# A change to a kernel

A Trainium2 kernel in raw Bass. Each change is traced through the code before it is run; then its result is given, and at the end why.

## The inputs

The reference program's inputs, by name, type and shape:

~~~text
x: float32 [8, 100, 512]
ctx_2048: float32 [8, 361, 512]
g_xattn: float32 [1]
g_ffn: float32 [1]
L0_xattn_Wq: float32 [512, 512]
L0_xattn_bq: float32 [512]
L0_xattn_Wkv: float32 [512, 1024]
L0_xattn_bkv: float32 [1024]
L0_xattn_Wp: float32 [512, 512]
L0_xattn_bp: float32 [512]
L0_ffn_Wg: float32 [16, 512]
L0_ffn_W1: float32 [16, 352, 512]
L0_ffn_W3: float32 [16, 352, 512]
L0_ffn_W2: float32 [16, 512, 352]
L0_ffn_Ws1: float32 [704, 512]
L0_ffn_Ws3: float32 [704, 512]
L0_ffn_Ws2: float32 [512, 704]
~~~

## The kernel

This version passes the check below. Parts that the changes do not touch are left out, as marked.

~~~python
import math
from contextlib import ExitStack
import concourse.bass as bass
from concourse import mybir
def gated_xattn_moe_kernel(
    nc: bass.Bass,
    x: bass.AP,
    ctx_t: bass.AP,
    g_xattn: bass.AP,
    g_ffn: bass.AP,
    wq: bass.AP,
    bq: bass.AP,
    wkv: bass.AP,
    bkv: bass.AP,
    wp: bass.AP,
    bp: bass.AP,
    wg_t: bass.AP,
    w_up: bass.AP,
    w_down: bass.AP,
    out: bass.AP,
):
    f32, bf16, i16 = mybir.dt.float32, mybir.dt.bfloat16, mybir.dt.int16
    u8, u16 = mybir.dt.uint8, mybir.dt.uint16
    ALU, ACT, AX = mybir.AluOpType, mybir.ActivationFunctionType, mybir.AxisListType
    P = 128
    NTOK, D = x.shape
    DC = D // P
    NKEY = ctx_t.shape[2]
    H, HD = 16, 32
    HG = P // HD
    NG = H // HG
    T = (NTOK + P - 1) // P
    TAIL = NTOK - (T - 1) * P
    KT = (NKEY + P - 1) // P
    KPAD = KT * P
    PAIRS = NKEY // 2
    PC = (PAIRS + P - 1) // P
    PPAD = PC * P
    VPAD = 2 * PPAD
    E = wg_t.shape[2]
    EX = w_up.shape[0]
    INTER = w_up.shape[2] // (2 * DC)
    IC = w_down.shape[2] // D
    IW = [min(P, INTER - P * c) for c in range(IC)]
    EG, TOPG, TOPK = 4, 2, 4
    SHARED = EX - E
    MAXT = (NTOK * TOPK - E) // P + E + 1
    MINT = NTOK * TOPK // P
    SU = SHARED * T
    PRE = 9
    POST = SU - PRE
    def shared_step(u):
        if u < PRE - T:
            return 0, u
        return (1, u - (PRE - T)) if u < PRE else (0, u - T)
    ADDED = [0, 4, 10, 16, 4 * T]
    POS_STEP = 3
    POS, TOT = 0, T * E
    LN_EPS = 1e-5
    QSCALE = 1.0 / math.sqrt(HD)
    LOG255 = math.log(255.0)
    BANK = 512
    NB = 3
    BLOCK_W = [PAIRS // NB + (1 if i < PAIRS % NB else 0) for i in range(NB)]
    BLOCK_A = [sum(BLOCK_W[:i]) for i in range(NB)]
    MAX_SPANS, MAX_BANK = [[(0, 0), (1, 0)], [(0, 1)], [(0, 2), (1, 1)], [(1, 2)]], [0, 2]
    EXP_SPANS, EXP_BANK = [[(0, i), (1, i)] for i in range(NB)], [3, 5]
    NM, NE, OUT_BANK = len(MAX_SPANS), len(EXP_SPANS), 7
    ctx = ExitStack()
    with ctx:
        def sb(name, shape, dt):
            return ctx.enter_context(nc.sbuf_tensor(name, shape, dt))
        def sem(name):
            return ctx.enter_context(nc.semaphore(name))
        key_parts = nc.dram_tensor("key_parts", [KPAD, H * P], bf16, kind="Internal").ap()
        expert_in = nc.dram_tensor("expert_in", [(MAXT + 1) * P, D], f32, kind="Internal").ap()
        expert_out = nc.dram_tensor("expert_out", [(MAXT + 1) * P, D], f32, kind="Internal").ap()
        ZEROED = [(expert_in, a) for a in range(MAXT + 1)]
        ZEROED += [(expert_out, a) for a in range(MINT, MAXT + 1)]
        arena_a = sb("arena_a", [P, DC * KPAD + 3 * DC * D], f32)
        arena_b = sb("arena_b", [P, 4608], f32)
        x_sb = sb("x_sb", [P, T, D], f32)
        bias_rows = sb("bias_rows", [P, 3, D], f32)
        bv_col = sb("bv_col", [P, NG], f32)
        xt = sb("xt", [P, T * D], f32)
        q_t = sb("q_t", [P, H, T * P], bf16)
        v_q = sb("v_q", [P, 2 * PC, D], bf16)
# ... lines 88 to 92 left out
        ident = sb("ident", [P, P], f32)
# ... lines 94 to 145 left out
        before = sb("before", [P, E, E], f32)
        before_g = sb("before_g", [P, EG, EG], f32)
        ps = ctx.enter_context(nc.psum_tensor("ps", [P, 8, BANK], f32))
# ... lines 149 to 151 left out
        def bf_view(a, cols):
            return arena_a[:, a:a + cols // 2].bitcast(bf16)
# ... lines 154 to 157 left out
        NK = len(k_t)
# ... lines 159 to 161 left out
        def p_room(words):
            at[0] += words
            return arena_a[:, at[0] - words:at[0]]
        p_u8 = [p_room(PPAD // 2).bitcast(u8) for _ in range(NP8)]
        pt_u8 = [p_room(PPAD // 2).bitcast(u8) for _ in range(NT8)]
        p_t = [p_room(PPAD).bitcast(bf16).rearrange("p (c q) -> p c q", q=P) for _ in range(NPT)]
        UPC, DNC = 2 * DC * INTER, IC * D
        SLOT = UPC + DNC
        RING = 3
        def slot_for(n):
            return 0 if n == 0 else 1 + (n - 1) % RING
        x_rows = xt[:, 0:2 * D].rearrange("p (b d) -> p b d", b=2)
        xe_t = xt[:, 2 * D:4 * D].rearrange("p (b k q) -> p b k q", b=2, k=DC)
        y_rows = xt[:, 4 * D:6 * D].rearrange("p (b d) -> p b d", b=2)
        xn = arena_b[:, 0:T * D].rearrange("p (t d) -> p t d", t=T)
        v_f = arena_b[:, 0:KPAD]
        v_i = arena_b[:, KPAD:KPAD + PPAD].bitcast(i16).rearrange("p (j i) -> p j i", j=2)
        v_b = arena_b[:, KPAD:KPAD + PPAD].bitcast(bf16)
        v_fs = [v_f, xt[:, 0:KPAD]]
        x_t = xt[:, :].rearrange("p (k q) -> p k q", k=DC)
        attn = xt[:, :].rearrange("p (t d) -> p t d", t=T)
        zero_tile = xt[:, KPAD:KPAD + D]
        q_f32 = q_t[:, :, :].rearrange("p h q -> p (h q)").bitcast(f32)
        attn_t = q_f32[:, 0:DC * T * P].rearrange("p (k q) -> p k q", k=DC)
        x2_t = q_f32[:, DC * T * P:2 * DC * T * P].rearrange("p (k q) -> p k q", k=DC)
        y_sb = v_q[:, :, :].rearrange("p c d -> p (c d)").bitcast(f32)[:, 0:T * D].rearrange("p (t d) -> p t d", t=T)
        wp_sb = w_qkv[:, 0, :, :]
        h_act = proj_f
        h_mul = proj_d
        h_t = proj_r
# ... lines 192 to 199 left out
        NGATHER = 8
# ... lines 201 to 203 left out
        CTX_PIECE = 6 * P
# ... lines 205 to 209 left out
        s_xn = sem("normed_ready")
# ... lines 211 to 258 left out
        s_rows = sem("token_rows_ready")
        s_slots = sem("slots_ready")
        s_zero = sem("zeros_ready")
        s_ztile = sem("zero_tile_ready")
        s_xz = sem("expert_in_zeroed")
        s_scat = [sem(f"tokens_scattered_{j}") for j in range(TOPK)]
        s_win = [sem(f"weights_in_{i}") for i in range(RING + 1)]
        s_wready = sem("expert_weights_ready")
        s_xr = [sem("expert_rows_in_0"), sem("expert_rows_in_1")]
        s_xtr = sem("expert_rows_transposes_done")
        s_xec = sem("expert_rows_transposed_copied")
        s_h = sem("up_products_done")
        s_silu = sem("silu_done")
        s_hm = sem("hidden_ready")
        s_htr = sem("hidden_transposes_done")
        s_ht = sem("hidden_transposed_copied")
        s_y = sem("down_product_done")
        s_ya = sem("down_product_read")
        s_ys = [sem("expert_rows_out_0"), sem("expert_rows_out_1")]
# ... lines 278 to 285 left out
        s_sp = sem("sp_waits_passed")
        def rows_in(s, q):
            return 16 * (s // 2 + 1) if isinstance(s, int) else (s - q) * 8 + 16
        NV = (NKEY + BANK - 1) // BANK
        LEAD = 3
        NP = T + KT
        def spread(a, shape):
            return a.unsqueeze(2).to_broadcast(shape)
        GT = HG * (T - 1) + 1
        NTILE = NG * GT
        LAST = (NG - 1) * GT
        HEADWISE = (HG - 2) * (T - 1)
        LAST_PLACES = [(NG - 1, (NG - 1) * HG + i // (T - 1), i % (T - 1)) for i in range(HEADWISE)]
# ... lines 299 to 302 left out
        def tile_place(n):
            if n >= LAST:
                return LAST_PLACES[n - LAST]
            g, r = divmod(n, GT)
            return (g, None, T - 1) if r == GT - 1 else (g, g * HG + r // (T - 1), r % (T - 1))
        COMPLETE = [LAST + LAST_PLACES.index((NG - 1, H - 1, t)) for t in range(T - 1)]
        LAST_TAIL = LAST + LAST_PLACES.index((NG - 1, None, T - 1))
        INV_LAG = 3
        INV_ORDER = sorted([(n, t) for t, n in enumerate(COMPLETE)] + [(LAST_TAIL, None)], key=lambda a: a[0])
        block = ctx.enter_context(nc.Block())
        @block.sync
        def _(sp):
            for t in range(T):
                rows = P if t < T - 1 else TAIL
                if t == T - 1:
                    sp.wait_ge(s_pad, 1)
                sp.dma_start(x_sb[0:rows, t, :], x[t * P:t * P + rows, :]).then_inc(s_x[t], 16)
                if t == 1:
                    sp.dma_start(w_qkv[:, 0, :, :], wq.rearrange("(k p) n -> p k n", p=P)).then_inc(s_wq, 16)
# ... lines 322 to 343 left out
            KQ = 4
            KROWS = KPAD // KQ
            def load_key_rows(head, r):
                sp.dma_start_transpose(k_t[head % NK][:, r * KROWS:(r + 1) * KROWS].unsqueeze(1),
                                       key_parts[r * KROWS:(r + 1) * KROWS, head * P:(head + 1) * P]
                                       ).then_inc(s_kt[head % NK], 16)
            def load_keys(head):
                for r in range(KQ):
                    load_key_rows(head, r)
            def transpose_values(g):
                sp.wait_ge(s_vb, g + 1)
                sp.dma_start_transpose(v_q[:, :, g * P:(g + 1) * P], v_b).then_inc(s_vq, 16)
            GROUP_AT = {NV * (g + 1) + LEAD: g for g in range(NG)}
            for kt in range(KT):
                sp.wait_ge(s_parts, kt + 1)
                if kt < 2:
                    sp.wait_ge(s_fourth, kt + 1)
                sp.dma_start(key_parts[kt * P:(kt + 1) * P, :],
                             parts[:, (T + kt) % 2].rearrange("p h g d -> p (h g d)")).then_inc(s_kp[(T + kt) % 2], 16)
                if kt == 0:
                    sp.wait_ge(s_ztile, 1)
                for rows, a in ZEROED[len(ZEROED) * kt // KT:len(ZEROED) * (kt + 1) // KT]:
                    sp.dma_start(rows[a * P:(a + 1) * P, :], zero_tile).then_inc(s_xz, 16)
                if kt in GROUP_AT and kt < KT - 1:
                    transpose_values(GROUP_AT[kt])
            sp.wait_ge(s_kp[T % 2], 16 * ((KT + 1) // 2))
            sp.wait_ge(s_kp[(T + 1) % 2], 16 * (KT // 2))
            sp.wait_ge(s_proj, NP)
            load_keys(0)
            for g in range(NG - 1):
                if NV * (g + 1) + LEAD >= KT - 1:
                    transpose_values(g)
# ... lines 376 to 378 left out
            def transpose_p(n):
                sp.wait_ge(s_exp, NE * (n + 1))
                if n >= NT8:
                    sp.wait_ge(s_conv, n - NT8 + 1)
                sp.dma_start_transpose(pt_u8[n % NT8].bitcast(u16).rearrange("p (c q) -> p c q", q=P),
                                       p_u8[n % NP8].bitcast(u16)).then_inc(s_pt[n % NT8], 16)
            for n in range(NTILE):
                g, head, t = tile_place(n)
# ... lines 387 to 400 left out
            def load_weights(n):
                slot = slot_for(n)
                sp.dma_start(arena_a[:, slot * SLOT:slot * SLOT + UPC], w_up[n]).then_inc(s_win[slot], 16)
                sp.dma_start(arena_a[:, slot * SLOT + UPC:(slot + 1) * SLOT], w_down[n]).then_inc(s_win[slot], 16)
            def weights_ready(n):
                sp.wait_ge(s_win[slot_for(n)], 32 * (1 if n == 0 else (n - 1) // RING + 1))
                sp.sem_inc(s_wready, 1)
# ... lines 408 to 415 left out
            for n in range(4, EX):
# ... lines 417 to 420 left out
                else:
                    if leaves == SHARED:
                        sp.wait_ge(s_slots, 1)
                    e = leaves - SHARED
                    sp.wait_ge(s_y, sp.value_load(end_step[0:1, e:e + 1], min_val=1, max_val=PRE + MAXT))
                    sp.sem_inc(s_sp, 1)
                load_weights(n)
            weights_ready(EX - 2)
            weights_ready(EX - 1)
            for t in range(T):
                rows = P if t < T - 1 else TAIL
                sp.wait_ge(s_store, t + 1)
                sp.dma_start(out[t * P:t * P + rows, :], y_sb[0:rows, t, :]).then_inc(s_done, 16)
            sp.wait_ge(s_done, 16 * T)
        @block.tensor
        def _(pe):
            mm = nc.tensor.matmul
            def transpose_tile(src, t, done, copied, base, bank=0):
                if t >= 2:
                    pe.wait_ge(copied, base + t - 1)
                for k in range(DC):
                    last = nc.tensor.transpose(ps[:, bank + t % 2, k * P:(k + 1) * P],
                                               src[:, t, k * P:(k + 1) * P], ident[:, :])
                last.then_inc(done, 1)
            def project(j):
                if j == 0:
# ... lines 447 to 455 left out
                for k in range(DC):
                    src = x_t[:, k, j * P:(j + 1) * P] if j < T else ctx_sb[:, k, (j - T) * P:(j - T + 1) * P]
                    last = mm(ps[:, 2 + j % 2, :], src, w_qkv[:, 0 if j < T else 1, k, :],
                              start=(k == 0), stop=(k == DC - 1))
                last.then_inc(s_proj, 1)
            pe.wait_ge(s_ident, 1)
            for t in range(T):
                pe.wait_ge(s_xn, t + 1)
                transpose_tile(xn, t, s_tr, s_xt, 0)
                if t in (1, 2):
# ... lines 466 to 501 left out
            def for_max(n, j):
                if not 0 <= n < NTILE:
                    return
                g, head, t = tile_place(n)
                if t == 0 and j == 0:
                    pe.wait_ge(s_kt[head % NK], 16 * 4 * (head // NK + 1))
                c = NM * n + j
                if c >= 2:
                    pe.wait_ge(s_max, c - 1)
                products(n, MAX_SPANS[j], MAX_BANK[c % 2]).then_inc(s_qa, 1)
            def for_exp(n, j):
                if not 0 <= n < NTILE:
                    return
                c = NE * n + j
                if c >= 2:
                    pe.wait_ge(s_exp, c - 1)
                products(n, EXP_SPANS[j], EXP_BANK[c % 2]).then_inc(s_qb, 1)
            def weigh_values(n):
                if not 0 <= n < NTILE:
                    return
                g, head, t = tile_place(n)
                a, w = (g * P, P) if head is None else (head * HD, HD)
                pe.wait_ge(s_conv, n + 1)
                if n:
                    pe.wait_ge(s_ao, n)
                for c in range(2 * PC):
                    last = mm(ps[:, OUT_BANK, 0:w], p_t[n % NPT][:, c, :], v_q[:, c, a:a + w],
                              start=(c == 0), stop=(c == 2 * PC - 1))
                last.then_inc(s_av, 1)
            pe.wait_ge(s_qt[0], 16 * ((T + 1) // 2))
            pe.wait_ge(s_qt[1], 16 * (T // 2))
# ... lines 533 to 552 left out
            def turn_attention(t):
                if t < T - 1:
                    pe.wait_ge(s_attn, t + 1)
                else:
                    pe.wait_ge(s_tout, 16 * HG)
                transpose_tile(attn, t, s_otr, s_ot, 0)
            def project_out(t):
                pe.wait_ge(s_ot, t + 1)
                if t >= 2:
                    pe.wait_ge(s_x1, t - 1)
                for k in range(DC):
                    last = mm(ps[:, 2 + t % 2, :], attn_t[:, k, t * P:(t + 1) * P], wp_sb[:, k, :],
                              start=(k == 0), stop=(k == DC - 1))
                last.then_inc(s_out, 1)
            def turn_normed(t):
                pe.wait_ge(s_xn, T + t + 1)
                transpose_tile(xn, t, s_tr, s_xt, T, 5)
            def route(r):
                pe.wait_ge(s_xt, T + r + 1)
                for k in range(DC):
                    last = mm(ps[:, 4, r * E:(r + 1) * E], x2_t[:, k, r * P:(r + 1) * P], wg_sb[:, k, :],
                              start=(k == 0), stop=(k == DC - 1))
                return last
# ... lines 576 to 606 left out
            def positions():
                pe.wait_ge(s_sel, 1)
                flat = lambda a: a.rearrange("p t e -> p (t e)")
                mm(ps[:, 0, POS:POS + T * E], upper[:, :], flat(sel[:, :, :]), start=True, stop=False)
                mm(ps[:, 0, POS:POS + T * E], ones[:, :], flat(sel_before[:, :, :]), start=False, stop=True)
                mm(ps[:, 0, TOT:TOT + E], ones[:, :], sel_total[:, :], start=True, stop=True).then_inc(s_pos, 1)
            def up(src, col, q, w):
                for k in range(DC):
                    last = mm(ps[:, 1 + 2 * q + w, 0:INTER], src(k),
                              arena_a[:, bass.ds(col + (w * DC + k) * INTER, INTER)],
                              start=(k == 0), stop=(k == DC - 1))
                return last
            def transpose_hidden(u, q):
                pe.wait_ge(s_hm, u + 1)
                if not isinstance(u, int) or u >= 1:
                    pe.wait_ge(s_ht, u)
                for c in range(IC):
                    last = nc.tensor.transpose(ps[0:IW[c], 5, c * P:(c + 1) * P],
                                               h_mul[:, q, c * P:c * P + IW[c]], ident[:, :])
                last.then_inc(s_htr, 1)
            def down(u, col, q):
                pe.wait_ge(s_ht, u + 1)
                if not isinstance(u, int) or u >= 2:
                    pe.wait_ge(s_ya, u - 1)
                for c in range(IC):
                    last = mm(ps[:, 6 + q, :], h_t[0:IW[c], q, c * P:(c + 1) * P],
                              arena_a[0:IW[c], bass.ds(col + UPC + c * D, D)], start=(c == 0), stop=(c == IC - 1))
                last.then_inc(s_y, 1)
            def transpose_rows(s, q):
                pe.wait_ge(s_xr[q], rows_in(s, q))
                if not isinstance(s, int) or s >= 1:
                    pe.wait_ge(s_xec, s)
                for k in range(DC):
                    last = nc.tensor.transpose(ps[:, 0, k * P:(k + 1) * P], x_rows[:, q, k * P:(k + 1) * P],
                                               ident[:, :])
                last.then_inc(s_xtr, 1)
            def shared(u, number, t, column_of, column_before):
                q = u % 2
                src = lambda k: x2_t[:, k, t * P:(t + 1) * P]
                if u >= 2:
                    pe.wait_ge(s_hm, number - 1)
                up(src, column_of, q, 0)
                if u:
                    transpose_hidden(number - 1, 1 - q)
                up(src, column_of, q, 1).then_inc(s_h, 1)
                if u:
                    down(number - 1, column_before, 1 - q)
            for u in range(PRE):
                part, t = shared_step(u)
                if u == POS_STEP:
                    positions()
                if u in (0, PRE - T):
                    pe.wait_ge(s_wready, part + 1)
                shared(u, u, t, part * SLOT, shared_step(max(u - 1, 0))[0] * SLOT)
            transpose_rows(0, 0)
            def column(s):
                return pe.value_load(weight_col[0:1, bass.ds(s, 1)], min_val=SLOT, max_val=RING * SLOT)
            def needed(s):
                return pe.value_load(weight_need[0:1, bass.ds(s, 1)], min_val=1, max_val=EX)
            def routed(s, q, col, need, col_before, look_up):
                u = PRE + s
                src = lambda k: xe_t[:, q, k, :]
                pe.wait_ge(s_wready, need)
                pe.wait_ge(s_xec, s + 1)
                pe.wait_ge(s_hm, u - 1)
                b = (PRE + q) % 2
                up(src, col, b, 0)
                found = look_up()
                transpose_hidden(u - 1, 1 - b)
                up(src, col, b, 1).then_inc(s_h, 1)
                transpose_rows(s + 1, 1 - q)
                down(u - 1, col_before, 1 - b)
                return found
            def pair(b, first):
                s0, s1 = b * 2, b * 2 + 1
                before = shared_step(PRE - 1)[0] * SLOT if first else column(s0 - 1)
                c0, need0 = column(s0), needed(s0)
                c1, need1 = routed(s0, 0, c0, need0, before, lambda: (column(s1), needed(s1)))
                routed(s1, 1, c1, need1, c0, lambda: None)
            pe.wait_ge(s_slots, 1)
# ... lines 687 to 696 left out
        def _(act):
            chain = [0]
            def link(ins):
                chain[0] += 1
                ins.then_inc(s_act, 1)
                act.wait_ge(s_act, chain[0])
            def copy_transposed(t, done, count, copied, dst, bank=0):
                act.wait_ge(done, count + t + 1)
                src = ps[:, bank + t % 2, :].rearrange("p (k q) -> p k q", k=DC)
                nc.scalar.copy(dst[:, :, t * P:(t + 1) * P], src).then_inc(copied, 1)
            def root(n, t):
                act.wait_ge(s_var, (n - 1) * T + t + 1)
                nc.scalar.activation(std[:, t:t + 1], std[:, t:t + 1], ACT.Sqrt).then_inc(s_std, 1)
            for t in range(T + 1):
# ... lines 711 to 714 left out
            def copy_values(v):
                g, c = divmod(v, NV)
                w = min(BANK, NKEY - c * BANK)
                act.wait_ge(s_vps, v + 1)
                if c == 0 and g >= 2:
                    act.wait_ge(s_vi, g - 1)
                nc.scalar.activation(v_fs[g % 2][:, c * BANK:c * BANK + w], ps[:, 4 + v % 2, 0:w], ACT.Identity,
                                     bias=bv_col[:, g:g + 1]).then_inc(s_vf, 1)
            act.wait_ge(s_small, 16 * 7)
            for kt in range(KT):
                j = T + kt
                act.wait_ge(s_kd, kt + 1)
                if kt < 2:
                    act.wait_ge(s_qt[j % 2], 16 * ((T + 1 - j % 2) // 2))
                else:
                    act.wait_ge(s_kp[j % 2], 16 * (kt // 2))
                nc.scalar.copy(parts[:, j % 2, :, 0, :], proj_d[:, j % 2, :].rearrange("p (h d) -> p h d", h=H)
                               ).then_inc(s_hi, 1)
                if kt > LEAD:
                    copy_values(kt - LEAD - 1)
                act.wait_ge(s_rest, kt + 1)
                nc.scalar.copy(parts[:, j % 2, :, 1, :], proj_r[:, j % 2, :].rearrange("p (h d) -> p h d", h=H)
                               ).then_inc(s_mid, 1)
            for v in range(KT - LEAD - 1, NG * NV):
                copy_values(v)
            act.wait_ge(s_small, 16 * 7)
            nc.scalar.activation(gates[:, :], gates[:, :], ACT.Tanh).then_inc(s_gate, 1)
            def exps(n):
                g, head, t = tile_place(n)
                step_of, sums = ((tail_step[:, g:g + 1], tail_sums[:, g, :]) if head is None else
                                 (q_step[:, head, t:t + 1], exp_sums[:, head, t, :]))
                act.wait_ge(s_bias, n + 1)
                if n >= NP8:
                    act.wait_ge(s_pt[(n - NP8) % NT8], 16 * ((n - NP8) // NT8 + 1))
                for j in range(NE):
                    a, w = BLOCK_A[j], BLOCK_W[j]
                    act.wait_ge(s_qb, NE * n + j + 1)
                    bank = EXP_BANK[(NE * n + j) % 2]
                    halves = p_u8[n % NP8].rearrange("p (i j) -> p j i", j=2)
# ... lines 754 to 756 left out
            def keep_output(n):
                g, head, t = tile_place(n)
                act.wait_ge(s_av, n + 1)
                if head is not None:
                    last = nc.scalar.copy(attn[:, t, head * HD:(head + 1) * HD], ps[:, OUT_BANK, 0:HD])
                else:
                    for j in range(HG):
                        own = slice(j * HD, (j + 1) * HD)
                        last = nc.scalar.copy(attn_tail[own, g, :], ps[own, OUT_BANK, own])
                last.then_inc(s_ao, 1)
            act.wait_ge(s_buf, NP8 + 1)
            act.wait_ge(s_tail, 16 * HG)
            for n in range(NTILE):
                exps(n)
                if n == 3:
                    act.wait_ge(s_vi, NG)
                if n >= 3:
                    keep_output(n - 3)
            def copy_attention(t):
                copy_transposed(t, s_otr, 0, s_ot, attn_t)
# ... lines 777 to 784 left out
            for t in range(T + 2):
# ... lines 786 to 789 left out
                else:
                    copy_transposed(t - 2, s_tr, T, s_xt, x2_t, 5)
            act.wait_ge(s_lgc, 1)
            nc.scalar.activation(score[:, :, :], logit[:, :, :], ACT.Exp).then_inc(s_sc, 1)
            def silu(u, q):
                act.wait_ge(s_h, u + 1)
                nc.scalar.activation(h_act[:, q, 0:INTER], ps[:, 1 + 2 * q, 0:INTER], ACT.Silu).then_inc(s_silu, 1)
            def copy_hidden(u, q):
                act.wait_ge(s_htr, u + 1)
                for c in range(IC):
                    last = nc.scalar.copy(h_t[0:IW[c], q, c * P:(c + 1) * P], ps[0:IW[c], 5, c * P:(c + 1) * P])
                last.then_inc(s_ht, 1)
            def copy_rows(s, q):
                act.wait_ge(s_xtr, s + 1)
                nc.scalar.copy(xe_t[:, q, :, :], ps[:, 0, :].rearrange("p (k q) -> p k q", k=DC)).then_inc(s_xec, 1)
            act.wait_ge(s_xz, 16 * len(ZEROED))
            for u in range(PRE):
                if u:
                    copy_hidden(u - 1, (u - 1) % 2)
                silu(u, u % 2)
            copy_rows(0, 0)
            def routed(s, q):
                copy_hidden(PRE + s - 1, (PRE + q + 1) % 2)
                silu(PRE + s, (PRE + q) % 2)
                copy_rows(s + 1, 1 - q)
            act.wait_ge(s_slots, 1)
            pairs = act.value_load(n_pairs[0:1, 0:1], min_val=(MINT + 1) // 2, max_val=MAXT // 2)
            with act.Fori(0, pairs) as b:
                for q in range(2):
                    routed(b * 2 + q, q)
            for u in range(PRE, SU):
                copy_hidden(pairs * 2 + u - 1, (u - 1) % 2)
                silu(pairs * 2 + u, u % 2)
            copy_hidden(pairs * 2 + SU - 1, 1)
        @block.vector
        def _(dve):
            v = nc.vector
            chain = [0]
            def link(ins):
                chain[0] += 1
                ins.then_inc(s_dve, 1)
                dve.wait_ge(s_dve, chain[0])
            def layer_norm(n, prepare):
                for t in range(T + 1):
                    if t < T:
                        prepare(t)
                        link(v.bn_stats(stats[:, t, :], x_sb[:, t, :]))
                        link(v.bn_aggr(mean_var[:, t, :], stats[:, t, :]))
                        v.tensor_scalar_add(std[:, t:t + 1], mean_var[:, t, 1:2], LN_EPS).then_inc(s_var, 1)
                    if t:
                        dve.wait_ge(s_std, (n - 1) * T + t)
                        link(v.reciprocal(std[:, t - 1:t], std[:, t - 1:t]))
                        v.tensor_scalar(xn[:, t - 1, :], x_sb[:, t - 1, :], mean_var[:, t - 1, 0:1],
                                        std[:, t - 1:t], ALU.subtract, ALU.mult).then_inc(s_xn, 1)
            layer_norm(1, lambda t: dve.wait_ge(s_x[t], 16))
            def bound_values(v_):
                g, c = divmod(v_, NV)
                w = min(BANK, NKEY - c * BANK)
                vals = v_fs[g % 2]
                dve.wait_ge(s_vf, v_ + 1)
                v.tensor_reduce(v_part[:, c:c + 1], vals[:, c * BANK:c * BANK + w], AX.X, ALU.max,
                                apply_absolute_value=True).then_inc(s_vmax, 1)
            def quantise_values(g):
                vals = v_fs[g % 2]
# ... lines 854 to 908 left out
            for i in range(NP8):
                v.memset(p_u8[i].bitcast(f32)[:, NKEY // 4:PPAD // 2], 0.0).then_inc(s_buf, 1)
            dve.wait_ge(s_xz, 16 * len(ZEROED))
            v.memset(attn[:, T - 1, :], 0.0).then_inc(s_buf, 1)
            dve.wait_ge(s_buf, NP8 + 1)
            dve.wait_ge(s_tail, 16 * HG)
            link(v.tensor_scalar(neg_tail_step[:, :], tail_step[:, :], -1.0, None, ALU.mult))
            def invert(inv, sums):
                link(v.tensor_reduce(inv, sums, AX.X, ALU.add))
                v.reciprocal(inv, inv).then_inc(s_inv, 1)
            def invert_tile(t):
                dve.wait_ge(s_exp, NE * (COMPLETE[t] + 1))
                invert(inv_sum[:, :, t], exp_sums[:, :, t, :])
            def invert_tails():
                dve.wait_ge(s_exp, NE * (LAST_TAIL + 1))
                invert(tail_inv[:, :], tail_sums[:, :, :])
            def maximum(n, j):
                blocks = MAX_SPANS[j]
                w = BLOCK_W[blocks[0][1]]
                dve.wait_ge(s_qa, NM * n + j + 1)
                bank = MAX_BANK[(NM * n + j) % 2]
                v.tensor_reduce(span_max[:, n % 2, j:j + 1], ps[:, bank:bank + len(blocks), 0:w], AX.XY, ALU.max
                                ).then_inc(s_max, 1)
# ... lines 932 to 963 left out
            def residual(t):
                dve.wait_ge(s_out, t + 1)
                link(v.tensor_tensor(proj_f[:, 0, :], ps[:, 2 + t % 2, :], bias_rows[:, 2, :], ALU.add))
                v.scalar_tensor_tensor(x_sb[:, t, :], proj_f[:, 0, :], gates[:, 0:1], x_sb[:, t, :],
                                       ALU.mult, ALU.add).then_inc(s_x1, 1)
                dve.wait_ge(s_x1, t + 1)
# ... lines 970 to 974 left out
            def compare(a, n, tmp, eq):
                shape = [P, T, n, n]
                other, own = a.unsqueeze(2).to_broadcast(shape), a.unsqueeze(3).to_broadcast(shape)
                link(v.tensor_tensor(tmp, other, own, ALU.is_gt))
                link(v.tensor_tensor(eq, other, own, ALU.is_equal))
            def ranks(dst, n, mask, tmp, eq):
                link(v.tensor_tensor(eq, eq, mask.unsqueeze(1).to_broadcast([P, T, n, n]), ALU.mult))
                link(v.tensor_tensor(tmp, tmp, eq, ALU.add))
                link(v.tensor_reduce(dst, tmp, AX.X, ALU.add))
# ... lines 984 to 1003 left out
            def compare_experts():
                compare(logit[:, :, :], E, rank_tmp, rank_eq)
            def rank_experts():
                ranks(rank[:, :, :], E, before[:, :, :], rank_tmp, rank_eq)
            def select():
                link(v.tensor_scalar(sel[:, :, :], rank[:, :, :], TOPK - 0.5, None, ALU.is_lt))
                link(v.tensor_scalar(sel[:, T - 1, :], sel[:, T - 1, :], valid[:, 0:1], None, ALU.mult))
                link(v.memset(sel_before[:, 0, :], 0.0))
                for t in range(1, T):
                    link(v.tensor_tensor(sel_before[:, t, :], sel_before[:, t - 1, :], sel[:, t - 1, :], ALU.add))
                v.tensor_tensor(sel_total[:, :], sel_before[:, T - 1, :], sel[:, T - 1, :], ALU.add).then_inc(s_sel, 1)
            def weigh_ranks():
                for j in range(TOPK):
                    link(v.scalar_tensor_tensor(pick[:, :, :], rank[:, :, :], float(j), score[:, :, :],
                                                ALU.is_equal, ALU.mult))
                    link(v.tensor_reduce(weight_j[:, j, :], pick[:, :, :], AX.X, ALU.add))
# ... lines 1020 to 1042 left out
            def place_weights():
                shape = [P, MAXT, E]
                link(v.tensor_tensor(past[:, :, :], end_tile[:, :].unsqueeze(1).to_broadcast(shape),
                                     tile_no[:, :].unsqueeze(2).to_broadcast(shape), ALU.is_le))
                link(v.tensor_reduce(tile_expert[:, :], past[:, :, :], AX.X, ALU.add))
                link(v.tensor_scalar(tile_expert[:, :], tile_expert[:, :], float(E - 1), None, ALU.min))
                link(v.tensor_scalar(weight_need[:, :], tile_expert[:, :], float(SHARED + 1), None, ALU.add))
                link(v.tensor_scalar(weight_col[:, :], tile_expert[:, :], 1.0 / RING, None, ALU.mult))
                link(v.tensor_scalar(tile_tmp[:, :], weight_col[:, :], -float(RING), float(SHARED), ALU.mult, ALU.add))
                link(v.tensor_tensor(tile_tmp[:, :], tile_tmp[:, :], tile_expert[:, :], ALU.add))
                v.tensor_scalar(weight_col[:, :], tile_tmp[:, :], float(SLOT), None, ALU.mult).then_inc(s_slots, 1)
            def gate(u, q):
                dve.wait_ge(s_silu, u + 1)
                if not isinstance(u, int) or u >= 2:
                    dve.wait_ge(s_htr, u - 1)
                v.tensor_tensor(h_mul[:, q, 0:INTER], ps[:, 2 + 2 * q, 0:INTER], h_act[:, q, 0:INTER],
                                ALU.mult).then_inc(s_hm, 1)
            def keep_shared(u, number):
                part, t = shared_step(u)
                dve.wait_ge(s_y, number + 1)
                if u < PRE and (part == 0 or t >= PRE - T):
                    v.tensor_copy(y_sb[:, t, :], ps[:, 6 + u % 2, :]).then_inc(s_ya, 1)
                else:
                    dve.wait_ge(s_ya, number)
                    v.tensor_tensor(y_sb[:, t, :], ps[:, 6 + u % 2, :], y_sb[:, t, :], ALU.add).then_inc(s_ya, 1)
            def keep_routed(s, q, stored):
                dve.wait_ge(s_y, PRE + s + 1)
                if stored is not None:
                    dve.wait_ge(s_ys[q], stored)
                v.tensor_copy(y_rows[:, q, :], ps[:, 6 + (PRE + q) % 2, :]).then_inc(s_ya, 1)
# ... lines 1073 to 1093 left out
            def keep_pair(b, first):
                gate(PRE + b * 2, PRE % 2)
                keep_routed(b * 2 - 1, 1, None if first else (b - 1) * 16)
                gate(PRE + b * 2 + 1, (PRE + 1) % 2)
                keep_routed(b * 2, 0, b * 16)
# ... lines 1099 to 1101 left out
            def add_gathered(n):
                t, j = divmod(n, TOPK)
                rows = P if t < T - 1 else TAIL
                dve.wait_ge(s_gat[n % NGATHER], 16 * (n // NGATHER + 1))
                if j:
                    dve.wait_ge(s_comb, n)
                v.scalar_tensor_tensor(y_sb[0:rows, t, :], gathered[0:rows, n % NGATHER, :],
                                       weight_j[0:rows, j, t:t + 1], y_sb[0:rows, t, :],
                                       ALU.mult, ALU.add).then_inc(s_comb, 1)
            def finish(t, kept):
                rows = P if t < T - 1 else TAIL
                dve.wait_ge(s_comb, (t + 1) * TOPK)
                dve.wait_ge(s_ya, kept)
                v.scalar_tensor_tensor(y_sb[0:rows, t, :], y_sb[0:rows, t, :], gates[0:rows, 1:2],
                                       x_sb[0:rows, t, :], ALU.mult, ALU.add).then_inc(s_store, 1)
            added, finished = 0, 0
            for k in range(POST):
# ... lines 1119 to 1126 left out
                if added < ADDED[k]:
                    dve.wait_ge(s_ya, pairs * 2 + u)
                while added < ADDED[k]:
                    add_gathered(added)
                    added += 1
                    if added == (finished + 1) * TOPK and finished <= u - 1 - T:
                        finish(finished, pairs * 2 + u)
                        finished += 1
            dve.wait_ge(s_comb, T * TOPK)
            keep_shared(SU - 1, pairs * 2 + SU - 1)
            for t in range(finished, T):
                finish(t, pairs * 2 + SU)
        @block.gpsimd
        def _(pool):
            p = nc.gpsimd
            p.memset(x_sb[:, T - 1, :], 0.0).then_inc(s_pad, 1)
            p.memset(ctx_sb[:, :, NKEY:KPAD], 0.0).then_inc(s_pool, 1)
            p.memset(ident[:, :], 0.0).then_inc(s_pool, 1)
            pool.wait_ge(s_pool, 2)
            p.affine_select(out=ident[:, :], in_=ident[:, :], compare_op=ALU.not_equal, fill=1.0, base=0,
# ... lines 1147 to 1159 left out
            p.affine_select(out=valid[:, :], in_=ones[:, 0:1], compare_op=ALU.is_gt, fill=0.0, base=TAIL,
                            pattern=[[0, 1]], channel_multiplier=-1).then_inc(s_zero, 1)
            p.iota(iota_i[:, :], [[1, MAXT]], base=0, channel_multiplier=0).then_inc(s_zero, 1)
            pool.wait_ge(s_zero, 2)
            p.tensor_copy(tile_no[:, :], iota_i[:, :]).then_inc(s_zero, 1)
            pool.wait_ge(s_zero, 3)
            p.tensor_scalar(thresholds[:, :], tile_no[:, 1:T], float(P), None, ALU.mult).then_inc(s_pool, 1)
            pool.wait_ge(s_proj, T)
            p.memset(zero_tile, 0.0).then_inc(s_ztile, 1)
            for kt in range(KT):
                j = T + kt
# ... lines 1171 to 1182 left out
            def normalise(i, done, t):
                pool.wait_ge(s_inv, i + 1)
                pool.wait_ge(s_ao, done + 1)
                inv = tail_inv[:, :] if t is None else inv_sum[:, :, t]
                p.tensor_scalar(inv, inv, 1e-8, None, ALU.max).then_inc(s_low, 1)
                pool.wait_ge(s_low, i + 1)
                if t is None:
                    p.tensor_tensor(attn_tail, attn_tail, spread(inv, [P, NG, HD]), ALU.mult).then_inc(s_tnorm, 1)
                else:
                    a = attn[:, t, :].rearrange("p (h d) -> p h d", h=H)
                    p.tensor_tensor(a, a, spread(inv, [P, H, HD]), ALU.mult).then_inc(s_attn, 1)
# ... lines 1194 to 1199 left out
                for i, (done, t) in enumerate(INV_ORDER):
                    if n == min(done + 3, max(done, NTILE - 2)):
                        normalise(i, done, t)
                if n == 12:
                    pool.wait_ge(s_wp, 16)
                    pool.wait_ge(s_vi, NG)
                if 12 <= n < 12 + DC:
                    p.tensor_scalar(wp_sb[:, n - 12, :], wp_sb[:, n - 12, :], v_step[:, n - 12:n - 11], None,
                                    ALU.mult).then_inc(s_wps, 1)
            pool.wait_ge(s_rows, 1)
            pool.wait_ge(s_xz, 16 * len(ZEROED))
            for n in range(T * TOPK):
                t, j = divmod(n, TOPK)
                rows = P if t < T - 1 else TAIL
                p.indirect_dma_start(out=expert_in, out_offset=bass.IndirectOffsetOnAxis(ap=slot_i[0:rows, j, t:t + 1], axis=0),
                                     in_=xn[0:rows, t, :], in_offset=None).then_inc(s_scat[j], 16)
            for j in range(TOPK):
                pool.wait_ge(s_scat[j], 16 * T)
            def load_rows(s, q):
                pool.dma_start(x_rows[:, q, :], expert_in[bass.ds(s * P, P), :]).then_inc(s_xr[q], 16)
            def store_rows(s, q):
                pool.wait_ge(s_ya, PRE + s + 1)
                pool.dma_start(expert_out[bass.ds(s * P, P), :], y_rows[:, q, :]).then_inc(s_ys[q], 16)
            load_rows(0, 0)
            load_rows(1, 1)
            pool.wait_ge(s_slots, 1)
            pairs = pool.value_load(n_pairs[0:1, 0:1], min_val=(MINT + 1) // 2, max_val=MAXT // 2)
            def move_pair(b, first):
                for q in range(2):
                    pool.wait_ge(s_xtr, b * 2 + q + 1)
                    load_rows(b * 2 + q + 2, q)
                    if not first:
                        store_rows(b * 2 + q - 2, q)
            move_pair(0, True)
            with pool.Fori(1, pairs) as b:
                move_pair(b, False)
            for q in range(2):
                store_rows(pairs * 2 - 2 + q, q)
            for q in range(2):
                pool.wait_ge(s_ys[q], pairs * 16)
                pool.sem_inc(s_all_out, 1)
            for n in range(T * TOPK):
                t, j = divmod(n, TOPK)
                rows = P if t < T - 1 else TAIL
                if n >= NGATHER:
# ... lines 1245 to 1248 left out
def kernel(**inputs):
# ... lines 1250 to 1253 left out
    P = 128
    a = {k: _np.asarray(v) for k, v in inputs.items()}
    x, ctx = a["x"], a["ctx_2048"]
    D = x.shape[-1]
    DC = D // P
    w1, w3, w2 = a["L0_ffn_W1"], a["L0_ffn_W3"], a["L0_ffn_W2"]
    E, I = w1.shape[:2]
# ... lines 1261 to 1263 left out
    IC = (I + P - 1) // P
    def up(w):
        return w.reshape(-1, I, DC, P).transpose(0, 3, 2, 1)
    def down(w):
        full = _np.zeros((w.shape[0], IC * P, D), w.dtype)
        full[:, :I] = w.transpose(0, 2, 1)
        return full.reshape(-1, IC, P, D).transpose(0, 2, 1, 3)
# ... lines 1271 to 1289 left out
    args = [nc.dram_tensor(f"in_{k}", v.shape, _mybir.dt.from_np(v.dtype), kind="ExternalInput").ap()
            for k, v in laid.items()]
    args.append(nc.dram_tensor("out_0", laid["x"].shape, _mybir.dt.float32, kind="ExternalOutput").ap())
# ... lines 1293 to 1296 left out
~~~

## The check

Each version is built for the chip and then run in the instruction-level simulator with its race detector on. The run must end, and the outputs must be finite and agree with the reference within bounds. A version can fail by a data race, a semaphore race, a deadlock, NaN or inf, wrong values, a read of memory that it has not written, or a refusal by the build. The simulator fills memory that was never written with NaN and refuses most reads of bytes that still belong to an earlier tile.

## Change 1, to the kernel above

~~~diff
--- before.py
+++ after.py
@@ -73,9 +73,9 @@
         def sem(name):
             return ctx.enter_context(nc.semaphore(name))
         key_parts = nc.dram_tensor("key_parts", [KPAD, H * P], bf16, kind="Internal").ap()
-        expert_in = nc.dram_tensor("expert_in", [(MAXT + 1) * P, D], f32, kind="Internal").ap()
+        expert_in = nc.dram_tensor("expert_in", [(MAXT + 2) * P, 2 * D], u16, kind="Internal").ap()
         expert_out = nc.dram_tensor("expert_out", [(MAXT + 1) * P, D], f32, kind="Internal").ap()
-        ZEROED = [(expert_in, a) for a in range(MAXT + 1)]
+        ZEROED = [(expert_in, a) for a in range(MAXT + 2)]
         ZEROED += [(expert_out, a) for a in range(MINT, MAXT + 1)]
         arena_a = sb("arena_a", [P, DC * KPAD + 3 * DC * D], f32)
         arena_b = sb("arena_b", [P, 4608], f32)
@@ -170,7 +170,7 @@
         RING = 3
         def slot_for(n):
             return 0 if n == 0 else 1 + (n - 1) % RING
-        x_rows = xt[:, 0:2 * D].rearrange("p (b d) -> p b d", b=2)
+        x_turned = xt[:, 0:2 * D].bitcast(u16).rearrange("p (b r q) -> p b r q", b=2, q=P)
         xe_t = xt[:, 2 * D:4 * D].rearrange("p (b k q) -> p b k q", b=2, k=DC)
         y_rows = xt[:, 4 * D:6 * D].rearrange("p (b d) -> p b d", b=2)
         xn = arena_b[:, 0:T * D].rearrange("p (t d) -> p t d", t=T)
@@ -179,6 +179,7 @@
         v_b = arena_b[:, KPAD:KPAD + PPAD].bitcast(bf16)
         v_fs = [v_f, xt[:, 0:KPAD]]
         x_t = xt[:, :].rearrange("p (k q) -> p k q", k=DC)
+        xn_halves = xt[:, :].bitcast(u16).rearrange("p (t h d) -> p t h d", t=T, h=2)
         attn = xt[:, :].rearrange("p (t d) -> p t d", t=T)
         zero_tile = xt[:, KPAD:KPAD + D]
         q_f32 = q_t[:, :, :].rearrange("p h q -> p (h q)").bitcast(f32)
@@ -265,7 +266,7 @@
         s_win = [sem(f"weights_in_{i}") for i in range(RING + 1)]
         s_wready = sem("expert_weights_ready")
         s_xr = [sem("expert_rows_in_0"), sem("expert_rows_in_1")]
-        s_xtr = sem("expert_rows_transposes_done")
+        s_half = sem("normed_halves_parted")
         s_xec = sem("expert_rows_transposed_copied")
         s_h = sem("up_products_done")
         s_silu = sem("silu_done")
@@ -363,7 +364,8 @@
                 if kt == 0:
                     sp.wait_ge(s_ztile, 1)
                 for rows, a in ZEROED[len(ZEROED) * kt // KT:len(ZEROED) * (kt + 1) // KT]:
-                    sp.dma_start(rows[a * P:(a + 1) * P, :], zero_tile).then_inc(s_xz, 16)
+                    sp.dma_start(rows[a * P:(a + 1) * P, :],
+                                 zero_tile.bitcast(u16) if rows is expert_in else zero_tile).then_inc(s_xz, 16)
                 if kt in GROUP_AT and kt < KT - 1:
                     transpose_values(GROUP_AT[kt])
             sp.wait_ge(s_kp[T % 2], 16 * ((KT + 1) // 2))
@@ -632,14 +634,6 @@
                     last = mm(ps[:, 6 + q, :], h_t[0:IW[c], q, c * P:(c + 1) * P],
                               arena_a[0:IW[c], bass.ds(col + UPC + c * D, D)], start=(c == 0), stop=(c == IC - 1))
                 last.then_inc(s_y, 1)
-            def transpose_rows(s, q):
-                pe.wait_ge(s_xr[q], rows_in(s, q))
-                if not isinstance(s, int) or s >= 1:
-                    pe.wait_ge(s_xec, s)
-                for k in range(DC):
-                    last = nc.tensor.transpose(ps[:, 0, k * P:(k + 1) * P], x_rows[:, q, k * P:(k + 1) * P],
-                                               ident[:, :])
-                last.then_inc(s_xtr, 1)
             def shared(u, number, t, column_of, column_before):
                 q = u % 2
                 src = lambda k: x2_t[:, k, t * P:(t + 1) * P]
@@ -658,7 +652,6 @@
                 if u in (0, PRE - T):
                     pe.wait_ge(s_wready, part + 1)
                 shared(u, u, t, part * SLOT, shared_step(max(u - 1, 0))[0] * SLOT)
-            transpose_rows(0, 0)
             def column(s):
                 return pe.value_load(weight_col[0:1, bass.ds(s, 1)], min_val=SLOT, max_val=RING * SLOT)
             def needed(s):
@@ -674,7 +667,6 @@
                 found = look_up()
                 transpose_hidden(u - 1, 1 - b)
                 up(src, col, b, 1).then_inc(s_h, 1)
-                transpose_rows(s + 1, 1 - q)
                 down(u - 1, col_before, 1 - b)
                 return found
             def pair(b, first):
@@ -799,19 +791,31 @@
                 for c in range(IC):
                     last = nc.scalar.copy(h_t[0:IW[c], q, c * P:(c + 1) * P], ps[0:IW[c], 5, c * P:(c + 1) * P])
                 last.then_inc(s_ht, 1)
-            def copy_rows(s, q):
-                act.wait_ge(s_xtr, s + 1)
-                nc.scalar.copy(xe_t[:, q, :, :], ps[:, 0, :].rearrange("p (k q) -> p k q", k=DC)).then_inc(s_xec, 1)
+            def turn_rows(s, q):
+                act.dma_start_transpose(x_turned[:, q, :, :], expert_in[bass.ds(s * P, P), :]).then_inc(s_xr[q], 16)
+            def join_halves(s, q):
+                act.wait_ge(s_xr[q], rows_in(s, q))
+                nc.scalar.copy(xe_t[:, q, :, :].rearrange("p k q -> p (k q)").bitcast(u16)
+                               .rearrange("p (r h) -> p r h", h=2),
+                               x_turned[:, q, :, :].rearrange("p (h k) q -> p (k q) h", h=2)).then_inc(s_xec, 1)
             act.wait_ge(s_xz, 16 * len(ZEROED))
             for u in range(PRE):
                 if u:
                     copy_hidden(u - 1, (u - 1) % 2)
                 silu(u, u % 2)
-            copy_rows(0, 0)
+            for j in range(TOPK):
+                act.wait_ge(s_scat[j], 16 * T)
+            turn_rows(0, 0)
+            turn_rows(1, 1)
+            join_halves(0, 0)
+            act.wait_ge(s_xec, 1)
+            turn_rows(2, 0)
             def routed(s, q):
                 copy_hidden(PRE + s - 1, (PRE + q + 1) % 2)
                 silu(PRE + s, (PRE + q) % 2)
-                copy_rows(s + 1, 1 - q)
+                join_halves(s + 1, 1 - q)
+                act.wait_ge(s_xec, s + 2)
+                turn_rows(s + 3, 1 - q)
             act.wait_ge(s_slots, 1)
             pairs = act.value_load(n_pairs[0:1, 0:1], min_val=(MINT + 1) // 2, max_val=MAXT // 2)
             with act.Fori(0, pairs) as b:
@@ -1206,33 +1210,27 @@
                 if 12 <= n < 12 + DC:
                     p.tensor_scalar(wp_sb[:, n - 12, :], wp_sb[:, n - 12, :], v_step[:, n - 12:n - 11], None,
                                     ALU.mult).then_inc(s_wps, 1)
+            for t in range(T):
+                pool.wait_ge(s_xn, T + t + 1)
+                p.tensor_copy(xn_halves[:, t, :, :],
+                              xn[:, t, :].bitcast(u16).rearrange("p (d h) -> p h d", h=2)).then_inc(s_half, 1)
+            pool.wait_ge(s_half, T)
             pool.wait_ge(s_rows, 1)
             pool.wait_ge(s_xz, 16 * len(ZEROED))
             for n in range(T * TOPK):
                 t, j = divmod(n, TOPK)
                 rows = P if t < T - 1 else TAIL
                 p.indirect_dma_start(out=expert_in, out_offset=bass.IndirectOffsetOnAxis(ap=slot_i[0:rows, j, t:t + 1], axis=0),
-                                     in_=xn[0:rows, t, :], in_offset=None).then_inc(s_scat[j], 16)
-            for j in range(TOPK):
-                pool.wait_ge(s_scat[j], 16 * T)
-            def load_rows(s, q):
-                pool.dma_start(x_rows[:, q, :], expert_in[bass.ds(s * P, P), :]).then_inc(s_xr[q], 16)
+                                     in_=xn_halves[0:rows, t, :, :].rearrange("p h d -> p (h d)"),
+                                     in_offset=None).then_inc(s_scat[j], 16)
             def store_rows(s, q):
                 pool.wait_ge(s_ya, PRE + s + 1)
                 pool.dma_start(expert_out[bass.ds(s * P, P), :], y_rows[:, q, :]).then_inc(s_ys[q], 16)
-            load_rows(0, 0)
-            load_rows(1, 1)
             pool.wait_ge(s_slots, 1)
             pairs = pool.value_load(n_pairs[0:1, 0:1], min_val=(MINT + 1) // 2, max_val=MAXT // 2)
-            def move_pair(b, first):
+            with pool.Fori(1, pairs) as b:
                 for q in range(2):
-                    pool.wait_ge(s_xtr, b * 2 + q + 1)
-                    load_rows(b * 2 + q + 2, q)
-                    if not first:
-                        store_rows(b * 2 + q - 2, q)
-            move_pair(0, True)
-            with pool.Fori(1, pairs) as b:
-                move_pair(b, False)
+                    store_rows(b * 2 + q - 2, q)
             for q in range(2):
                 store_rows(pairs * 2 - 2 + q, q)
             for q in range(2):
~~~

### Trace

1. Hunks in order.
- `expert_in` becomes `[(MAXT + 2) * P, 2 * D]` u16, with one more tile in `ZEROED`.
- `x_rows` is replaced by `x_turned`, u16, over the same `xt[:, 0:2*D]`.
- `xn_halves`, a u16 view of the whole of `xt`, is added.
- Semaphore `s_xtr` goes and `s_half` comes.
- SP zeroing uses `zero_tile.bitcast(u16)` for `expert_in`.
- PE loses `transpose_rows`, with its waits on `s_xr` and `s_xec` and its writes to bank 0.
- ACT loses `copy_rows` and gains `turn_rows` and `join_halves`, waits on `s_scat`, and DMA transposes that increment `s_xr`.
- Pool gains seven copies into `xn_halves` and scatters from there. It loses the `s_scat` waits, `load_rows`, and the waits on `s_xtr`.

2. Sizes. One bank holds DC*P columns in the transposes and H*HD = 512, so D = 512 and DC = 4. `ADDED` has five entries indexed by `range(POST)` and ends in `4 * T`; POST = 2T - 9 = 5 gives T = 7 with SHARED = 2. `xt` is then 3584 words. `x_turned` is words 0..1023, shape [128, 2, 8, 128]; `xe_t` is 1024..2047; `y_rows` is 2048..3071. `xn_halves` is 7*2*512 u16 = 3584 words, an exact fit. No SBUF is added.

3. Layout of a scattered row. `xn[:, t, :].bitcast(u16)` has 1024 elements, low half first. `"p (d h) -> p h d"` puts 512 low halves and then 512 high halves. Column c is h*512 + k*128 + p. The transpose gives `x_turned[p, r, token]` = row[token][r*128+p], the same shape convention as `transpose_values`, so r = h*4 + k. `join_halves` reads it as `"p (h k) q -> p (k q) h"` and writes u16 index 2*(k*128+token)+h of `xe_t`. That rebuilds each fp32 word with its low half first. k step 128 and q step 1 merge into one dimension, so the input is [P, 512, 2] with steps 1 and 512.

4. Are the copies bit-exact? Even if Pool and ACT convert u16 through fp32, integers up to 65535 are exact there. Both operands are in SBUF, so the 4-byte rule for PSUM writes does not apply. A u16 stream has no NaN pattern.

5. Pool copies against attention data. `xn_halves[:, t]` covers words 512t..512t+511, exactly `attn[:, t]`. Does PE still read that tile? Pool waits `s_xn >= T + t + 1`. The second normalisation of tile t follows `residual(t)`, which waits `s_out >= t+1`; `project_out(t)` waits `s_ot >= t+1`; ACT's copy waits `s_otr`. So the transposes of attn tile t have completed for t = 0, 3 and 6 alike. The tail tile's incoming DMA is covered by `s_tout` in the same chain. Zeroing reads of words 2944..3455 ended at DVE's `s_xz` wait, which precedes the `s_buf` count that ACT awaits before writing attention outputs.

6. Could another temporary live in `xt` during routing? Declarations such as `rank_tmp` and `gathered` are in omitted lines. None of the printed views of `xt` other than `xn_halves`, `x_turned` and `xe_t` is used between the normalisation and the first routed step. This part remains undecided and no fault can rest on it.

7. Scatter. Pool waits `s_half >= 7`, after seven increments, then `s_rows` and all of `s_xz`. Source rows are 2048 bytes, matching 1024 u16 destinations. Zeroing finishes before scatter writes. The source is now `xt`; who overwrites it? The first are `turn_rows(0, 0)` and `turn_rows(1, 1)`, after ACT waits each `s_scat[j] >= 16*7 = 112`, all seven scatters of each j. `xe_t` follows on ACT. `y_rows` is written by `keep_routed(0)`, which needs `s_y >= 10`, so a PE step behind `s_xec >= 1`, behind those waits. Closed.

8. Removed Pool waits. `s_scat` had guarded `load_rows`, now ACT's job with the wait carried over. `s_xtr` had guarded `x_rows` reuse. `store_rows` keeps `s_ya >= PRE+s+1`. With pairs = n the loop stores 0..2n-3, then 2n-2 and 2n-1. `y_rows` reuse is held by DVE's `s_ys` waits, which also keep one store per semaphore in flight.

9. ACT ring. Prologue: turn 0 to slot 0, turn 1 to slot 1, join 0 at `s_xr[0] >= 16`, `s_xec >= 1`, turn 2 to slot 0. Step s=0: join 1 at `s_xr[1] >= 16`, `s_xec >= 2`, turn 3 to slot 1. Step s=1: `rows_in(2, 0)` = 32, join 2, `s_xec >= 3`, turn 4 to slot 0. Middle, b=5, q=0: join 11 at 10*8+16 = 96, the sixth load of slot 1. A new transpose on a semaphore is issued only after the previous one's full count, so the two never mix. The `s_xec` wait guards `x_turned` from overwrite during the join.

10. `xe_t` reuse. `join_halves(s+1, 1-q)` overwrites what step s-1 used. It follows `silu(PRE+s)`, which waits `s_h >= PRE+s+1`; PE completes matmuls in order, so step s-1's products are done. PE reads slot q only after `s_xec >= s+1`.

11. Could PE and ACT block each other? For s=0 PE needs `s_xec >= 1`, available after ACT's PRE steps. ACT's `silu(8)` needs PE's step 8 only. The scatter was needed at the same place before, through `s_xtr`. At s=1 PE needs join 1, which ACT runs after `silu(9)`, already signalled by `up(src, col, b, 1)`. `copy_hidden(PRE+s-1)` needs `transpose_hidden(u-1)`, issued before that second `up`. No cycle.

12. Bounds. The last turn is s+3 with s = 2*pairs-1, tile 2*pairs+2. The old last load was 2*pairs+1 in MAXT+1 tiles, which fits at the maximum only for odd MAXT; then the new one is MAXT+1, the last of MAXT+2. For the tile count of the data the margin depends on `n_pairs`, whose computation is omitted. Every tile is zeroed, so extra tiles are defined. The last two turns stay unread and only write `x_turned`, which no printed later line uses.

13. Transpose rules. ACT is an HWDGE queue, the element is 2 bytes, partitions number 128, the destination is SBUF, and slots start 2048 bytes apart. The Trainium skill's DMA page warns that transposing streams on SP and ACT corrupt each other when in flight together. SP's `transpose_p` results are awaited before conversion and feed the attention outputs, so they end before `s_xn` passes T. A register-held row offset on a transpose source is new for this kernel; the Trainium skill does not say it is barred.

14. PE after the removal. Bank 0 gets no writer after `positions()`. Banks 1 to 4 keep `s_hm`, bank 5 keeps `s_ht`, banks 6 and 7 keep `s_ya`. Omitted `place_tokens` and `choose_groups` are not part of the diff.

15. Weighing. No certain fault emerged. The riskiest new access is the transpose into `x_turned` over `xn_halves`, closed by `act.wait_ge(s_scat[j], 16 * T)`. Residual risks are the dynamic transpose source at build and an unseen alias of `xt`. The forecast is a pass.

Verdict before the run: it passes the check (chance of passing: 76 in 100).

### Result

The version failed with a semaphore race.

~~~text
SemaphoreRace: The program ends on core 0 but no engine of the core is ordered after these semaphore increments. Wait for each on core 0 before the program ends (a plain Pool drain also waits for Pool's own DMAs):
  semaphore $191 expert_rows_in_0: Activation (I-8125) (incremented it to 304)
  semaphore $192 expert_rows_in_1: Activation (I-8101) (incremented it to 288)
~~~

## Trying a fix

The message says that the program ends while no engine is ordered after Activation's last increments of `s_xr[0]` (to 304) and `s_xr[1]` (to 288). `turn_rows(s + 3, 1 - q)` runs ahead of the joins. The last step, s = 2*pairs-1, issues tile 2*pairs+2, so `s_xr[0]` receives pairs+2 transposes and `s_xr[1]` pairs+1: 19 and 18 with pairs = 17. The last joins wait only for 16*(pairs+1) = 288 and 16*pairs = 272. The change moved these loads from Pool, whose closing drain covers its own DMAs, to Activation. This repair waits for both full counts. The end of Activation's stream holds `pairs` already and delays no later work there. The scatter, store and `s_half` increments keep their waits.

~~~diff
--- before.py
+++ after.py
@@ -826,4 +826,6 @@
                 silu(pairs * 2 + u, u % 2)
             copy_hidden(pairs * 2 + SU - 1, 1)
+            act.wait_ge(s_xr[0], pairs * 16 + 32)
+            act.wait_ge(s_xr[1], pairs * 16 + 16)
         @block.vector
         def _(dve):
~~~

With pairs = 17 the waits ask for 304 and 288, exactly the final counts, so they order Activation after both transposes and cannot deadlock. No memory is added, and Pool already uses `pairs * 16` in a wait. The remaining risk is a wrong value in the u16 path, since the message says nothing of the outputs. The layout recounts correctly, so a pass is likely. Chance of passing: 90 in 100.

The patched version passed the check.

The run confirms that the two end waits close the fault and that the u16 path gives right values; the patched version was not run on a chip. The patch cures it, keeps the whole change and gives up no overlap. The two unread transposes are still issued, now awaited. That Pool's "closing drain covers its own DMAs" is a guess: no printed line shows that drain, so it is only likely.

## Why change 1 failed

The rule is the message's: some engine of the core must be ordered after each DMA increment before the program ends, whether or not anything reads the data.

Before the change the row loads were Pool's. PE's `transpose_rows` waited for loads up to 2*pairs. Load 2*pairs+1 had no printed wait even then; likely it was covered by the message's exemption, a Pool drain for Pool's own DMAs. Activation's transposes have no such cover.

Chip harm is unclear. No printed line reads the data, but without the waits a transpose could still write `x_turned` and raise its semaphore after the program ends, and the Trainium skill's DMA page wants a DMA semaphore at 0 at first use.

The trace in hindsight. Step 12 had the fault in hand and closed it on the wrong question. It worked out the last turn as "tile 2*pairs+2" and wrote that "The last two turns stay unread and only write `x_turned`". It judged the bytes and never asked who waits for the `.then_inc(s_xr[q], 16)` of those turns. Step 9 followed the ring through its prologue and a middle trip, but not the last trip, where comparing the last turn with the last join on each semaphore shows the gap.

Step 15 then named only the dynamic source and an unseen alias as residual risks, and left these increments out. Step 12 also likened the new last turn to the old last load without noting that the issuer had changed from Pool to ACT. The exemption for Pool's own DMAs appears only in the message, but the missing waits themselves are visible in the code.

Step 13's worry about a register-held source offset was not borne out: the patched version keeps that offset, and it built and passed. The passing run also bears out the layout and slot-reuse steps, 3, 4 and 10.

To carry over. When a prefetch loop is moved or deepened, compare the last DMA issued on each semaphore with the last count waited for, even if its data is never read. Recheck this when the issuing engine changes, above all from Pool to another engine.
